# A change to a kernel

A Trainium2 kernel in raw Bass for eight cores. Each change is traced through the code before it is run; then its result is given, and at the end why.

## The inputs

The reference program's inputs, by name, type and shape, before any split over the cores:

~~~text
L0_attn_x: float32 [8, 2048, 1024]
L0_attn_Wq: float32 [1024, 1024]
L0_attn_Wk: float32 [1024, 256]
L0_attn_Wv: float32 [1024, 256]
L0_attn_Wo: float32 [1024, 1024]
L0_ffn_router_weight: float32 [16, 1024]
L0_ffn_e_bias: float32 [16]
L0_ffn_gate_w: float32 [16, 512, 1024]
L0_ffn_up_w: float32 [16, 512, 1024]
L0_ffn_down_w: float32 [16, 1024, 512]
L0_ffn_sh_gate_w: float32 [1024, 1024]
L0_ffn_sh_up_w: float32 [1024, 1024]
L0_ffn_sh_down_w: float32 [1024, 1024]
L1_attn_W_qkv: float32 [1024, 3072]
L1_attn_b_qkv: float32 [3072]
L1_attn_W_out: float32 [1024, 1024]
L1_attn_b_out: float32 [1024]
L1_ffn_w_gate: int32 [3072, 1024]
L1_ffn_w_up: int32 [3072, 1024]
L1_ffn_w_down: int32 [1024, 3072]
~~~

## The kernel

This version passes the check below. Parts that the changes do not touch are left out, as marked.

~~~python
import numpy as np
import ml_dtypes
import concourse.bass as bass
import concourse.mybir as mybir
from concourse.bass_utils import run_bass_kernel_spmd
F32 = mybir.dt.float32
F32R = mybir.dt.float32r
BF16 = mybir.dt.bfloat16
I32 = mybir.dt.int32
AF = mybir.ActivationFunctionType
ALU = mybir.AluOpType
AX = mybir.AxisListType
D = 1024
T = 2048
NCORE = 8
HD = 64
TC = 512
NTC = T // TC
NHC = D // 128
EPS = 1e-5
NE = 16
NXP = NE + 2
FF1 = 3072
NIC1 = FF1 // 128
DQ = 1.0 / 127.0
L0_PAIRS = [(0, 4), (1, 5), (2, 6), (3, 7), (8, 12), (9, 13), (10, 14), (11, 15)]
def build_program():
# ... lines 28 to 58 left out
    cmask = dt("cmask", [128, 4 * TC], BF16, kind="ExternalInput").ap()
# ... lines 60 to 62 left out
    A16 = 55296
    A32 = 5120
    C_ID, C_EB, C_BQK, C_BOUT, C_EPS = 0, 128, 144, 160, 168
    B_R2T, B_BR0, B_RWP = 0, 128, 256
    def sem(name):
        return nc.alloc_semaphore(name=name)
    def sems(name, n):
        return [nc.alloc_semaphore(name=f"{name}{i}") for i in range(n)]
# ... lines 71 to 89 left out
    c_tab, c_vw, c_bv = sems("c_tab", 2), sems("c_vw", 2), sem("c_bv")
    c_kw = [sems(f"c{l}_kw", 2) for l in range(2)]
    c_qw = [sems(f"c{l}_qw", 2) for l in range(2)]
# ... lines 93 to 95 left out
    c_ms, c_kmm, c_kev = sems("c_ms", 2), sems("c_kmm", 2), sems("c_kev", 2)
    c_krot, c_krope = sem("c_krot"), sem("c_krope")
    c_vmm, c_vev = sems("c_vmm", 2), sems("c_vev", 2)
    c_qmm, c_qev, c_qrot, c_qr = sems("c_qmm", 2), sem("c_qev"), sem("c_qrot"), sems("c_qr", 2)
    c_s, c_exp, c_msk, c_av = sems("c_s", 2), sems("c_exp", 2), sem("c_msk"), sems("c_av", 2)
    c_oev, c_rcp, c_bc, c_nrm = sems("c_oev", 2), sems("c_rcp", 2), sems("c_bc", 2), sems("c_nrm", 2)
    c_opj, c_fuse = sems("c_opj", 2), sems("c_fuse", 2)
    with (
        nc.sbuf_tensor("xn_sb", [128, NHC * T], BF16) as xn_sb,
        nc.sbuf_tensor("g_sb", [128, NHC * T], BF16) as g_sb,
        nc.sbuf_tensor("a16t", [128, A16], BF16) as a16t,
        nc.sbuf_tensor("a32t", [128, A32], F32) as a32t,
        nc.sbuf_tensor("cst32", [128, 192], F32) as cst32,
        nc.sbuf_tensor("cst16", [128, 1280], BF16) as cst16,
        nc.sbuf_tensor("axr", [128, 2048], F32R) as axr,
        nc.sbuf_tensor("cstr", [128, 128], F32R) as cstr,
        nc.sbuf_tensor("oneh_sb", [16, 16 * 128], BF16) as oneh_sb,
        nc.psum_tensor("pst0", [128, 1024], F32) as pst0,
        nc.psum_tensor("pst1", [128, 1024], F32) as pst1,
        nc.psum_tensor("pb4", [128, 512], F32) as pb4,
        nc.psum_tensor("pb5", [128, 512], F32) as pb5,
        nc.psum_tensor("pb6", [128, 512], F32) as pb6,
        nc.psum_tensor("pb7", [128, 512], F32) as pb7,
        nc.Block() as block,
    ):
        pst = [pst0, pst1]
        pb = [pst0[:, 0:512], pst0[:, 512:1024], pst1[:, 0:512], pst1[:, 512:1024],
              pb4[:, :], pb5[:, :], pb6[:, :], pb7[:, :]]
# ... lines 124 to 140 left out
        def xn(hc, t0, n):
            return xn_sb[:, hc * T + t0: hc * T + t0 + n]
        class Att:
            def __init__(self, L):
# ... lines 145 to 159 left out
                o += 16 * 65 * self.nvh
                self.qa, self.qb = [o, o + TC], [o + 2 * TC, o + 3 * TC]
                o += 4 * TC
# ... lines 163 to 165 left out
                self.pt = [o, o + 2 * TC]
                o += 6 * TC
# ... lines 168 to 173 left out
                self.cs = self.cm = o
                o += 2 * T if L == 0 else 4 * TC
                self.nrm = A16 - 1024
                assert o <= A16 if L else o <= A16
                self.sums, self.rcf, self.rt = 0, 2 * TC, 4 * TC
                self.xin = [6 * TC, 7 * TC]
                self.xout = [8 * TC, 9 * TC]
# ... lines 181 to 185 left out
            def vcol(self, kc, h):
                a = self.vtm + kc * 65 * self.nvh + h * 65
                return a16t[:, a:a + 65]
            def heads(self, p):
                if self.L == 0:
                    return p // 4, 2 * (p // 4), 2 * (p // 4) + 1
                return p, 2 * p, 2 * p + 1
            def masked(self, qc):
                return 32 * qc
        atts = [Att(0), Att(1)]
        def avb(qi):
            return (pb4, pb5) if qi % 2 == 0 else (pb6, pb7)
        def pbo(fc):
            return pb6 if fc % 2 == 0 else pb5
# ... lines 200 to 215 left out
        def ffn_done(e, L):
            e.wait_ge(e_gev if L == 0 else f_gev, 8 * NTC)
            e.wait_ge(e_dn if L == 0 else f_d, NXP * NTC if L == 0 else 32)
# ... lines 219 to 230 left out
        def gate_src(e, half):
            return (l0_g2[e, half], l0_u2[e, half]) if e < NE else (l0_sg2[e - NE, half], l0_su2[e - NE, half])
        def down_src(e):
            return l0_d2[e] if e < NE else l0_sd2[e - NE]
# ... lines 235 to 265 left out
        def g_wo(g, a, grp):
            if grp >= 2:
                g.wait_ge(c_opj[a.L], 8 * (grp - 1))
            fc = grp % 8
            g.dma_start(out=a16t[:, a.wob[fc % 2]:a.wob[fc % 2] + 1024],
                        in_=a.wo[fc]).then_inc(c_wo[a.L][fc % 2], 16)
        def g_att(g, a):
            L = a.L
# ... lines 274 to 277 left out
            else:
                g.dma_start(out=a16t[:, a.cm:a.cm + 4 * TC], in_=cmask[:, :]).then_inc(c_tab[L], 16)
# ... lines 280 to 286 left out
            for qi in range(32):
# ... lines 288 to 294 left out
                if qc >= 1:
                    if p == 0:
                        g_wo(g, a, (qc - 1) * 8)
                    if p < 7:
                        g_wo(g, a, (qc - 1) * 8 + p + 1)
            for fc in range(8):
                g_wo(g, a, 24 + fc)
        def g_end(g):
            g.wait_ge(s_cst, 160)
            for L in range(2):
                g.wait_ge(c_wo[L][0], 16 * 16)
                g.wait_ge(c_wo[L][1], 16 * 16)
        @block.gpsimd
        def _(g):
            g_consts(g)
            g_norm(g, 0)
            g_experts(g)
            g_att(g, atts[0])
            g_norm(g, 1)
            g_ffn(g)
            g_att(g, atts[1])
            g_end(g)
# ... lines 317 to 341 left out
        def q_att(q, a):
            L = a.L
# ... lines 344 to 357 left out
        def _(q):
            q_norm(q, 0)
            q_experts(q)
            q_att(q, atts[0])
            q_norm(q, 1)
            q_att(q, atts[1])
            q.wait_ge(c_st8[1][0], 16 * 16)
            q.wait_ge(c_st8[1][1], 16 * 16)
# ... lines 366 to 493 left out
        def t_kv(t, a):
            L = a.L
            for c in range(a.nkv):
                t.wait_ge(c_kw[L][c % 2], 16 * (c // 2 + 1))
                for tc in range(NTC):
                    n = c * NTC + tc
                    if n:
                        t.wait_ge(c_kev[L], n)
                    for hc in range(NHC):
                        i = t.matmul(pb6[:, :], a16t[:, a.wqb[c % 2] + hc * 128:a.wqb[c % 2] + (hc + 1) * 128],
                                     xn(hc, tc * TC, TC), start=(hc == 0), stop=(hc == NHC - 1))
                    i.then_inc(c_kmm[L], 1)
                    if L == 0:
                        t.wait_ge(c_kev[0], n + 1)
                        if n:
                            t.wait_ge(c_krope, n)
                        t.matmul(pb7[:, :], cst16[:, B_R2T:B_R2T + 128], a16t[:, a.qt:a.qt + TC],
                                 start=True, stop=True).then_inc(c_krot, 1)
            t.wait_ge(c_vw[L], 16)
            if L == 0:
                t.wait_ge(c_krope, a.nkv * NTC)
            for tt in range(16):
                for hf in range(a.nhalf):
                    n = tt * a.nhalf + hf
                    if n:
                        t.wait_ge(c_vev[L], n)
                    for hc in range(NHC):
                        w0 = a.sh + hc * a.vwid + hf * 512
                        i = t.matmul(pb7[0:128, 0:a.wvw], xn(hc, tt * 128, 128), a16t[:, w0:w0 + a.wvw],
                                     start=(hc == 0), stop=(hc == NHC - 1))
                    i.then_inc(c_vmm[L], 1)
        def t_out_mm(t, a, grp, p2, qi):
            fc, qcd = grp % 8, grp // 8
            L = a.L
            if p2 == 0:
                t.wait_ge(c_wo[L][fc % 2], 16 * (grp // 2 + 1))
                t.wait_ge(c_nrm[L], qi)
                if grp >= 2:
                    t.wait_ge(c_fuse[L], grp - 1)
            t.matmul(pbo(fc)[:, :], a16t[:, a.wob[fc % 2] + p2 * 128:a.wob[fc % 2] + p2 * 128 + 128],
                     a16t[:, a.oall[qcd % 2] + p2 * TC:a.oall[qcd % 2] + (p2 + 1) * TC],
                     start=(p2 == 0), stop=(p2 == 7)).then_inc(c_opj[L], 1)
        def t_bc(t, a, qi):
            L = a.L
            va, vb = avb(qi)
            t.wait_ge(c_rcp[L], qi + 1)
            t.wait_ge(c_oev[L], qi + 1)
            t.matmul(va[:, :], cst16[:, B_BR0:B_BR0 + 128], a16t[:, a.nrm:a.nrm + TC], start=True, stop=True)
            t.matmul(vb[:, :], cst16[:, B_BR0:B_BR0 + 128], a16t[:, a.nrm + TC:a.nrm + 2 * TC],
                     start=True, stop=True).then_inc(c_bc[L], 1)
        def t_av(t, a, qi, kc):
            L = a.L
            qc, p = qi // 8, qi % 8
            kch, kva, kvb = a.heads(p)
            va, vb = avb(qi)
            if kc == 0:
                if qi >= 2:
                    t.wait_ge(c_nrm[L], qi - 1)
                if qi >= 9:
                    t.wait_ge(c_fuse[L], qi - 8)
            if L == 1 and kc >= 4 * qc:
                t.wait_ge(c_msk, 4 * qi + kc - 4 * qc + 1)
            else:
                t.wait_ge(c_exp[L], a.base[qi] + kc + 1)
            last = kc == a.nkc[qc] - 1
            pt = a.pt[kc % 2]
            t.matmul(va[0:65, :], a.vcol(kc, kva), a16t[:, pt:pt + TC], start=(kc == 0), stop=last)
            t.matmul(vb[0:65, :], a.vcol(kc, kvb), a16t[:, pt + TC:pt + 2 * TC],
                     start=(kc == 0), stop=last).then_inc(c_av[L], 1)
        def t_att(t, a):
            L = a.L
            ffn_done(t, L)
            t.wait_ge(c_ms[L], 1)
            t_kv(t, a)
            t.wait_ge(c_kev[L], a.nkv * NTC)
            t.wait_ge(c_vev[L], 16 * a.nhalf)
            for qi in range(32):
                qc, p = qi // 8, qi % 8
                wp = p % 2
                kch, kva, kvb = a.heads(p)
                base, nkc = a.base[qi], a.nkc[qc]
                t.wait_ge(c_qw[L][wp], 16 * (qi // 2 + 1))
                if qi:
                    t.wait_ge(c_exp[L], base)
                for hc in range(NHC):
                    i = t.matmul(pst1[:, 0:512], a16t[:, a.wqb[wp] + hc * 128:a.wqb[wp] + (hc + 1) * 128],
                                 xn(hc, qc * TC, TC), start=(hc == 0), stop=(hc == NHC - 1))
                i.then_inc(c_qmm[L], 1)
                if L == 0:
                    t.wait_ge(c_qev, qi + 1)
                    t.matmul(pst1[:, 512:1024], cst16[:, B_R2T:B_R2T + 128], a16t[:, a.qt:a.qt + TC],
                             start=True, stop=True).then_inc(c_qrot, 1)
                t.wait_ge(c_qr[L], qi + 1)
                grp = qi - 8
                done = 0
                for kc in range(nkc):
                    if kc >= 2:
                        t.wait_ge(c_exp[L], base + kc - 1)
                    k0 = a.kfm + kch * T + kc * 128
                    t.matmul(pst[kc % 2][:, 0:512], a16t[:, k0:k0 + 128], a16t[:, a.qa[wp]:a.qa[wp] + TC],
                             start=True, stop=True)
                    t.matmul(pst[kc % 2][:, 512:1024], a16t[:, k0:k0 + 128], a16t[:, a.qb[wp]:a.qb[wp] + TC],
                             start=True, stop=True).then_inc(c_s[L], 1)
                    if kc == 1 and qi:
                        t_bc(t, a, qi - 1)
                    if kc >= 1:
                        t_av(t, a, qi, kc - 1)
                    if grp >= 0 and kc >= 4:
                        for _ in range(2 if kc >= nkc - 2 else 1):
                            if done < 8:
                                t_out_mm(t, a, grp, done, qi)
                                done += 1
                t_av(t, a, qi, nkc - 1)
                while grp >= 0 and done < 8:
                    t_out_mm(t, a, grp, done, qi)
                    done += 1
            t_bc(t, a, 31)
            for grp in range(24, 32):
                for p2 in range(8):
                    t_out_mm(t, a, grp, p2, 32)
        @block.tensor
        def _(t):
            t.wait_ge(s_cst, 160)
            t_norm(t, 0)
            t_experts(t)
            t_att(t, atts[0])
            t_norm(t, 1)
            t_ffn(t)
            t_att(t, atts[1])
# ... lines 623 to 670 left out
        def s_rcp(s, a, qi):
            L = a.L
            va, vb = avb(qi)
            s.wait_ge(c_av[L], a.base[qi + 1])
            if qi:
                s.wait_ge(c_bc[L], qi)
            s.activation(a32t[0:1, a.rcf:a.rcf + TC], va[64:65, :], AF.Ln)
            s.activation(a32t[0:1, a.rcf + TC:a.rcf + 2 * TC], vb[64:65, :], AF.Ln)
            s.drain()
            s.activation(a16t[0:1, a.nrm:a.nrm + 2 * TC], a32t[0:1, a.rcf:a.rcf + 2 * TC],
                         AF.Exp, scale=-1.0).then_inc(c_rcp[L], 1)
        def s_att(s, a):
            L = a.L
            s.wait_ge(c_ms[L], 1)
            for qi in range(32):
                qc = qi // 8
                if qi:
                    s_rcp(s, a, qi - 1)
                for kc in range(a.nkc[qc]):
                    i = a.base[qi] + kc
                    s.wait_ge(c_s[L], i + 1)
                    if kc >= 2:
                        s.wait_ge(c_av[L], i - 1)
                    elif qi:
                        s.wait_ge(c_av[L], a.base[qi])
                    pt = a.pt[kc % 2]
                    s.activation(a16t[:, pt:pt + 2 * TC], pst[kc % 2][:, 0:1024], AF.Exp,
                                 scale=0.125).then_inc(c_exp[L], 1)
            s_rcp(s, a, 31)
        @block.scalar
        def _(s):
            s.wait_ge(s_cst, 160)
            s_norm(s, 0)
            s_experts(s)
            s_att(s, atts[0])
            s_norm(s, 1)
            s_ffn(s)
            s_att(s, atts[1])
        def v_norm(v, L):
            if L == 1:
                v.wait_ge(c_opj[0], 256)
                v.wait_ge(c_bc[0], 32)
# ... lines 713 to 750 left out
        def v_router(v, tc):
            def at(o, n):
                return a32t[:, o:o + n]
# ... lines 754 to 761 left out
            S = at(o_scb, 64)
# ... lines 763 to 765 left out
            GS, MID, LH = at(o_rs + 64, 16), at(o_rs + 80, 16), at(o_rs + 96, 16)
# ... lines 767 to 773 left out
            PH, PL = at(o_rs + 80, 8), at(o_rs + 96, 8)
# ... lines 775 to 848 left out
        def v_rope(v, a, ps, t0, outs, signal):
            v.tensor_tensor(a32t[:, a.rt:a.rt + TC], ps, a16t[:, a.cs + T + t0:a.cs + T + t0 + TC], ALU.mult)
            v.tensor_tensor(a32t[:, a.rt + TC:a.rt + 2 * TC], a16t[:, a.qt:a.qt + TC],
                            a16t[:, a.cs + t0:a.cs + t0 + TC], ALU.mult)
            v.drain()
            for o, p0, p1 in outs:
                i = v.tensor_tensor(a16t[p0:p1, o:o + TC], a32t[p0:p1, a.rt:a.rt + TC],
                                    a32t[p0:p1, a.rt + TC:a.rt + 2 * TC], ALU.add)
            i.then_inc(signal, 1)
            v.drain()
        def v_kv(v, a):
            L = a.L
            v.wait_ge(c_tab[L], 16)
            for c in range(a.nkv):
                for tc in range(NTC):
                    n = c * NTC + tc
                    o = a.kfm + c * T + tc * TC
                    v.wait_ge(c_kmm[L], n + 1)
                    if L == 0:
                        if n:
                            v.wait_ge(c_krot, n)
                        v.tensor_copy(a16t[:, a.qt:a.qt + TC], pb6[:, :]).then_inc(c_kev[0], 1)
                        v.wait_ge(c_krot, n + 1)
                        v_rope(v, a, pb7[:, :], tc * TC, [(o, 0, 128)], c_krope)
                    else:
                        v.tensor_scalar(a16t[:, o:o + TC], pb6[:, :], cst32[:, C_BQK + 8 + c:C_BQK + 9 + c],
                                        None, ALU.add).then_inc(c_kev[1], 1)
            if L == 1:
                v.wait_ge(c_bv, 16)
            nh = a.wvw // HD
            for tt in range(16):
                for hf in range(a.nhalf):
                    v.wait_ge(c_vmm[L], tt * a.nhalf + hf + 1)
                    d0 = a.vtm + tt * 65 * a.nvh + hf * 8 * 65
                    dst = a16t[:, d0:d0 + nh * 65].rearrange("p (h w) -> p h w", w=65)[:, :, 0:64]
                    src = pb7[0:128, 0:a.wvw].rearrange("p (h w) -> p h w", w=64)
                    if L == 1:
                        v.tensor_tensor(dst, src, a16t[:, a.bvb + hf * 512:a.bvb + hf * 512 + a.wvw].rearrange(
                            "p (h w) -> p h w", w=64), ALU.add).then_inc(c_vev[1], 1)
                    else:
                        v.tensor_copy(dst, src).then_inc(c_vev[0], 1)
        def v_oev(v, a, qi):
            L = a.L
            qc, p = qi // 8, qi % 8
            va, vb = avb(qi)
            blk = a.oall[qc % 2] + p * TC
            v.wait_ge(c_av[L], a.base[qi + 1])
            if qc >= 2 and p == 0:
                v.wait_ge(c_opj[L], 64 * (qc - 1))
            v.tensor_copy(a16t[0:64, blk:blk + TC], va[0:64, :])
            v.tensor_copy(a16t[64:128, blk:blk + TC], vb[0:64, :]).then_inc(c_oev[L], 1)
        def v_nrm(v, a, qi):
            L = a.L
            qc, p = qi // 8, qi % 8
            va, vb = avb(qi)
            blk = a.oall[qc % 2] + p * TC
            v.wait_ge(c_bc[L], qi + 1)
            v.tensor_tensor(a16t[0:64, blk:blk + TC], a16t[0:64, blk:blk + TC], va[0:64, :], ALU.mult)
            v.tensor_tensor(a16t[64:128, blk:blk + TC], a16t[64:128, blk:blk + TC], vb[64:128, :],
                            ALU.mult).then_inc(c_nrm[L], 1)
        def v_fuse(v, a, grp):
            L = a.L
            fc, qcd = grp % 8, grp // 8
            xp = fc % 2
            xo = a32t[:, a.xout[xp]:a.xout[xp] + TC]
            v.wait_ge(c_opj[L], 8 * (grp + 1))
            v.wait_ge(c_xl[L][xp], 16 * (grp // 2 + 1))
            if grp >= 2:
                v.wait_ge(c_st8[L][xp], 16 * (grp // 2))
            v.scalar_tensor_tensor(xo, pbo(fc)[:, :],
                                   cst32[:, C_BOUT + fc:C_BOUT + fc + 1] if L == 1 else 0.0,
                                   g_sb[:, fc * T + qcd * TC:fc * T + qcd * TC + TC], ALU.add, ALU.mult)
            v.drain()
            v.tensor_tensor(xo, xo, a32t[:, a.xin[xp]:a.xin[xp] + TC], ALU.add).then_inc(c_fuse[L], 1)
        def v_att(v, a):
            L = a.L
            ffn_done(v, L)
            for tt in range(16):
                v.memset(a16t[:, a.vtm + tt * 65 * a.nvh:a.vtm + (tt + 1) * 65 * a.nvh].rearrange(
                    "p (h w) -> p h w", w=65)[:, :, 64:65], 1.0)
            for i in range(2):
                v.memset(a16t[64:128, a.qa[i]:a.qa[i] + TC], 0.0)
                v.memset(a16t[0:64, a.qb[i]:a.qb[i] + TC], 0.0)
            v.memset(a16t[:, a.nrm:a.nrm + 2 * TC], 0.0).then_inc(c_ms[L], 1)
            v_kv(v, a)
            for qi in range(32):
                qc, p = qi // 8, qi % 8
                wp = p % 2
                v.wait_ge(c_qmm[L], qi + 1)
                if L == 0:
                    v.tensor_copy(a16t[:, a.qt:a.qt + TC], pst1[:, 0:512]).then_inc(c_qev, 1)
                    v.wait_ge(c_qrot, qi + 1)
                    if qi >= 2:
                        v.wait_ge(c_s[L], a.base[qi - 1])
                    v_rope(v, a, pst1[:, 512:1024], qc * TC,
                           [(a.qa[wp], 0, 64), (a.qb[wp], 64, 128)], c_qr[0])
                else:
                    if qi >= 2:
                        v.wait_ge(c_s[L], a.base[qi - 1])
                    v.tensor_scalar(a16t[0:64, a.qa[wp]:a.qa[wp] + TC], pst1[0:64, 0:512],
                                    cst32[0:64, C_BQK + p:C_BQK + p + 1], None, ALU.add)
                    v.tensor_scalar(a16t[64:128, a.qb[wp]:a.qb[wp] + TC], pst1[64:128, 0:512],
                                    cst32[64:128, C_BQK + p:C_BQK + p + 1], None, ALU.add).then_inc(c_qr[1], 1)
                if qi:
                    v_oev(v, a, qi - 1)
                for kc in range(a.nkc[qc]):
                    if kc == 1 and qi:
                        v_nrm(v, a, qi - 1)
                    if L == 1 and kc >= 4 * qc:
                        j = kc - 4 * qc
                        cm = a16t[:, a.cm + j * TC:a.cm + (j + 1) * TC]
                        pt = a.pt[kc % 2]
                        v.wait_ge(c_exp[1], a.base[qi] + kc + 1)
                        v.tensor_tensor(a16t[:, pt:pt + TC], a16t[:, pt:pt + TC], cm, ALU.mult)
                        v.tensor_tensor(a16t[:, pt + TC:pt + 2 * TC], a16t[:, pt + TC:pt + 2 * TC], cm,
                                        ALU.mult).then_inc(c_msk, 1)
                if qi >= 8:
                    v_fuse(v, a, qi - 8)
            v_oev(v, a, 31)
            v_nrm(v, a, 31)
            for grp in range(24, 32):
                v_fuse(v, a, grp)
        @block.vector
        def _(v):
            v.wait_ge(s_cst, 160)
            v_norm(v, 0)
            v_experts(v)
            v_att(v, atts[0])
            v_norm(v, 1)
            v_ffn(v)
            v_att(v, atts[1])
    return nc
def _host_inputs(inputs):
# ... lines 982 to 1020 left out
    for hc in range(8):
# ... lines 1022 to 1063 left out
    cm = np.zeros((128, 4 * TC), f32)
    for j in range(4):
        kk = np.arange(128)[:, None] + 128 * j
        qq = np.arange(TC)[None, :]
        cm[:, j * TC:(j + 1) * TC] = (kk <= qq).astype(f32)
# ... lines 1069 to 1098 left out
    outs = [np.ascontiguousarray(np.asarray(r["out"]).T) for r in res.results]
    return np.stack(outs, axis=0).astype(np.float32)
~~~

## The check

Each version is built for the chip and then run in the instruction-level simulator with its race detector on. The run must end, and the outputs must be finite and agree with the reference within bounds. A version can fail by a data race, a semaphore race, a deadlock, NaN or inf, wrong values, a read of memory that it has not written, or a refusal by the build. The simulator fills memory that was never written with NaN and refuses most reads of bytes that still belong to an earlier tile. The race detector takes semaphore waits and drains, with what follows from them, as order. Queue order serves between TensorE's matmuls and transposes, except in the row-tile case below; on another engine it does not order a compute instruction's write after an earlier compute instruction's read, whatever the distance. It also counts as data races, when nothing orders them, two engines on one PSUM bank and 32-partition quadrant, reads included; two matmuls from different row tiles of one tiling mode into one bank and quadrant; and two Pool instructions in which different Q7 cores both read or both write the same 16 partitions, the cores being counted from each operand's start partition. A wait on an engine's compute instruction covers its earlier compute instructions. Most reads of SBUF or PSUM bytes last written under another tensor's name are refused, padding included.

## Change 1, to the kernel above

~~~diff
--- before.py
+++ after.py
@@ -56,7 +56,7 @@
     rwp_b = dt("rwp_b", [128, 1024], BF16, kind="ExternalInput").ap()
     r2t = dt("r2t", [128, 128], BF16, kind="ExternalInput").ap()
     cs2 = dt("cs2", [128, 2 * T], F32, kind="ExternalInput").ap()
-    cmask = dt("cmask", [128, 4 * TC], BF16, kind="ExternalInput").ap()
+    cmask = dt("cmask", [128, 256], BF16, kind="ExternalInput").ap()
     oneh = dt("oneh", [16, 16 * 128], BF16, kind="ExternalInput").ap()
     epsc = dt("epsc", [128, 1], F32, kind="ExternalInput").ap()
     br0 = dt("br0", [128, 128], BF16, kind="ExternalInput").ap()
@@ -97,8 +97,8 @@
     c_krot, c_krope = sem("c_krot"), sem("c_krope")
     c_vmm, c_vev = sems("c_vmm", 2), sems("c_vev", 2)
     c_qmm, c_qev, c_qrot, c_qr = sems("c_qmm", 2), sem("c_qev"), sem("c_qrot"), sems("c_qr", 2)
-    c_s, c_exp, c_msk, c_av = sems("c_s", 2), sems("c_exp", 2), sem("c_msk"), sems("c_av", 2)
-    c_oev, c_rcp, c_bc, c_nrm = sems("c_oev", 2), sems("c_rcp", 2), sems("c_bc", 2), sems("c_nrm", 2)
+    c_s, c_exp, c_av = sems("c_s", 2), sems("c_exp", 2), sems("c_av", 2)
+    c_ox, c_oy, c_nrm = sems("c_ox", 2), sems("c_oy", 2), sems("c_nrm", 2)
     c_opj, c_fuse = sems("c_opj", 2), sems("c_fuse", 2)
     with (
         nc.sbuf_tensor("xn_sb", [128, NHC * T], BF16) as xn_sb,
@@ -157,46 +157,51 @@
                 self.kfm = o
                 o += self.nkv * T
                 self.vtm = o
-                o += 16 * 65 * self.nvh
-                self.qa, self.qb = [o, o + TC], [o + 2 * TC, o + 3 * TC]
-                o += 4 * TC
+                o += 16 * self.vwid
+                self.q = [o, o + TC, o + 2 * TC]
+                o += 3 * TC
                 self.qt = o
                 self.bvb = o
                 o += TC if L == 0 else 1024
-                self.pt = [o, o + 2 * TC]
-                o += 6 * TC
+                self.pt = [o + 2 * TC * i for i in range(4)]
+                o += 8 * TC
                 self.sh = o
                 self.oall = [o, o + NHC * TC]
                 o += 2 * NHC * TC
                 self.wqb = [o, o + 1024]
                 self.wob = [o + 2048, o + 3072]
                 o += 4096
+                self.ones = o
+                o += 64
                 self.cs = self.cm = o
-                o += 2 * T if L == 0 else 4 * TC
-                self.nrm = A16 - 1024
-                assert o <= A16 if L else o <= A16
-                self.sums, self.rcf, self.rt = 0, 2 * TC, 4 * TC
-                self.xin = [6 * TC, 7 * TC]
-                self.xout = [8 * TC, 9 * TC]
+                o += 2 * T if L == 0 else 256
+                assert o <= A16
+                self.ysum, self.rcf, self.rt = 0, TC, 2 * TC
+                self.xin = [4 * TC, 5 * TC]
+                self.xout = [6 * TC, 7 * TC]
                 self.nkc = [16] * 4 if L == 0 else [4 * qc + 4 for qc in range(4)]
                 self.base = [0]
                 for qc in range(NTC):
                     for p in range(8):
                         self.base.append(self.base[-1] + self.nkc[qc])
-            def vcol(self, kc, h):
-                a = self.vtm + kc * 65 * self.nvh + h * 65
-                return a16t[:, a:a + 65]
+                self.tile = [(qi, kc) for qi in range(32) for kc in range(self.nkc[qi // 8])]
+            def first(self, qi, kc):
+                j = kc - 4 * (qi // 8)
+                return 128 * j if self.L and j > 0 else 0
+            def units(self, qi, kc):
+                n = self.nkc[qi // 8]
+                if self.L == 0:
+                    cutoff = [0, 0, 0, 0, 1, 2, 4, 6, 7, 8, 8, 10, 12, 13, 14, 15, 17]
+                    return cutoff[kc], cutoff[kc + 1]
+                if n == 4:
+                    return 2 * kc, 2 * kc + 2
+                u = [16 * k // n for k in (kc, kc + 1)]
+                return [x if x <= 8 else x + 1 for x in u]
             def heads(self, p):
                 if self.L == 0:
                     return p // 4, 2 * (p // 4), 2 * (p // 4) + 1
                 return p, 2 * p, 2 * p + 1
-            def masked(self, qc):
-                return 32 * qc
         atts = [Att(0), Att(1)]
-        def avb(qi):
-            return (pb4, pb5) if qi % 2 == 0 else (pb6, pb7)
-        def pbo(fc):
-            return pb6 if fc % 2 == 0 else pb5
         def g_consts(g):
             g.dma_start(out=cst32[:, C_ID:C_ID + 128], in_=ident[:, :]).then_inc(s_cst, 16)
             g.dma_start(out=cst32[:, C_EB:C_EB + 16], in_=l0_eb[:, :]).then_inc(s_cst, 16)
@@ -276,7 +281,7 @@
             if L == 0:
                 g.dma_start(out=a16t[:, a.cs:a.cs + 2 * T], in_=cs2[:, :]).then_inc(c_tab[L], 16)
             else:
-                g.dma_start(out=a16t[:, a.cm:a.cm + 4 * TC], in_=cmask[:, :]).then_inc(c_tab[L], 16)
+                g.dma_start(out=a16t[:, a.cm:a.cm + 256], in_=cmask[:, :]).then_inc(c_tab[L], 16)
                 g.dma_start(out=a16t[:, a.bvb:a.bvb + 1024], in_=l1_bvbc[:, :]).then_inc(c_bv, 16)
             for c in range(a.nkv):
                 if c >= 2:
@@ -292,13 +297,10 @@
                     g.wait_ge(c_qmm[L], qi - 1)
                 g.dma_start(out=a16t[:, a.wqb[p % 2]:a.wqb[p % 2] + 1024],
                             in_=a.wq[p]).then_inc(c_qw[L][p % 2], 16)
-                if qc >= 1:
-                    if p == 0:
-                        g_wo(g, a, (qc - 1) * 8)
-                    if p < 7:
-                        g_wo(g, a, (qc - 1) * 8 + p + 1)
-            for fc in range(8):
-                g_wo(g, a, 24 + fc)
+                if qi >= 9:
+                    g_wo(g, a, qi - 9)
+            for grp in range(23, 32):
+                g_wo(g, a, grp)
         def g_end(g):
             g.wait_ge(s_cst, 160)
             for L in range(2):
@@ -491,126 +493,157 @@
                                          a16t[:, f_ohp + ic * 1024 + tcc * TC:f_ohp + ic * 1024 + (tcc + 1) * TC],
                                          start=(ic == 0), stop=(ic == NIC1 - 1))
                         i.then_inc(f_d, 1)
+        def t_krot(t, a, n):
+            t.wait_ge(c_kev[0], n + 1)
+            if n >= 2:
+                t.wait_ge(c_krope, n - 1)
+            t.matmul(pb[4 + n % 2], cst16[:, B_R2T:B_R2T + 128], a16t[:, a.qt:a.qt + TC],
+                     start=True, stop=True).then_inc(c_krot, 1)
         def t_kv(t, a):
             L = a.L
             for c in range(a.nkv):
                 t.wait_ge(c_kw[L][c % 2], 16 * (c // 2 + 1))
                 for tc in range(NTC):
                     n = c * NTC + tc
-                    if n:
-                        t.wait_ge(c_kev[L], n)
+                    if n >= 4:
+                        t.wait_ge(c_kev[L], n - 3)
                     for hc in range(NHC):
-                        i = t.matmul(pb6[:, :], a16t[:, a.wqb[c % 2] + hc * 128:a.wqb[c % 2] + (hc + 1) * 128],
+                        i = t.matmul(pb[n % 4], a16t[:, a.wqb[c % 2] + hc * 128:a.wqb[c % 2] + (hc + 1) * 128],
                                      xn(hc, tc * TC, TC), start=(hc == 0), stop=(hc == NHC - 1))
                     i.then_inc(c_kmm[L], 1)
-                    if L == 0:
-                        t.wait_ge(c_kev[0], n + 1)
-                        if n:
-                            t.wait_ge(c_krope, n)
-                        t.matmul(pb7[:, :], cst16[:, B_R2T:B_R2T + 128], a16t[:, a.qt:a.qt + TC],
-                                 start=True, stop=True).then_inc(c_krot, 1)
+                    if L == 0 and n:
+                        t_krot(t, a, n - 1)
+            if L == 0:
+                t_krot(t, a, a.nkv * NTC - 1)
             t.wait_ge(c_vw[L], 16)
-            if L == 0:
-                t.wait_ge(c_krope, a.nkv * NTC)
+            t.wait_ge(c_kev[L], a.nkv * NTC)
             for tt in range(16):
                 for hf in range(a.nhalf):
                     n = tt * a.nhalf + hf
-                    if n:
-                        t.wait_ge(c_vev[L], n)
+                    if n >= 2:
+                        t.wait_ge(c_vev[L], n - 1)
                     for hc in range(NHC):
                         w0 = a.sh + hc * a.vwid + hf * 512
-                        i = t.matmul(pb7[0:128, 0:a.wvw], xn(hc, tt * 128, 128), a16t[:, w0:w0 + a.wvw],
+                        i = t.matmul(pb[6 + n % 2][:, 0:a.wvw], xn(hc, tt * 128, 128), a16t[:, w0:w0 + a.wvw],
                                      start=(hc == 0), stop=(hc == NHC - 1))
                     i.then_inc(c_vmm[L], 1)
-        def t_out_mm(t, a, grp, p2, qi):
+        def t_qmm(t, a, qi, hc):
+            L = a.L
+            wp = qi % 2
+            if hc == 0:
+                t.wait_ge(c_qw[L][wp], 16 * (qi // 2 + 1))
+                if qi:
+                    t.wait_ge(c_qev if L == 0 else c_qr[1], qi)
+                if L == 0 and qi >= 11:
+                    t.wait_ge(c_fuse[0], qi - 10)
+            i = t.matmul(pb6[:, :], a16t[:, a.wqb[wp] + hc * 128:a.wqb[wp] + (hc + 1) * 128],
+                         xn(hc, qi // 8 * TC, TC), start=(hc == 0), stop=(hc == NHC - 1))
+            if hc == NHC - 1:
+                i.then_inc(c_qmm[L], 1)
+        def t_qrot(t, a, qi):
+            t.wait_ge(c_qev, qi + 1)
+            if qi:
+                t.wait_ge(c_qr[0], qi)
+            t.matmul(pb7[:, :], cst16[:, B_R2T:B_R2T + 128], a16t[:, a.qt:a.qt + TC],
+                     start=True, stop=True).then_inc(c_qrot, 1)
+        def t_out_mm(t, a, grp, p2, bank):
             fc, qcd = grp % 8, grp // 8
             L = a.L
             if p2 == 0:
                 t.wait_ge(c_wo[L][fc % 2], 16 * (grp // 2 + 1))
-                t.wait_ge(c_nrm[L], qi)
-                if grp >= 2:
-                    t.wait_ge(c_fuse[L], grp - 1)
-            t.matmul(pbo(fc)[:, :], a16t[:, a.wob[fc % 2] + p2 * 128:a.wob[fc % 2] + p2 * 128 + 128],
+                t.wait_ge(c_nrm[L], 8 * (qcd + 1))
+            t.matmul(bank, a16t[:, a.wob[fc % 2] + p2 * 128:a.wob[fc % 2] + p2 * 128 + 128],
                      a16t[:, a.oall[qcd % 2] + p2 * TC:a.oall[qcd % 2] + (p2 + 1) * TC],
                      start=(p2 == 0), stop=(p2 == 7)).then_inc(c_opj[L], 1)
-        def t_bc(t, a, qi):
-            L = a.L
-            va, vb = avb(qi)
-            t.wait_ge(c_rcp[L], qi + 1)
-            t.wait_ge(c_oev[L], qi + 1)
-            t.matmul(va[:, :], cst16[:, B_BR0:B_BR0 + 128], a16t[:, a.nrm:a.nrm + TC], start=True, stop=True)
-            t.matmul(vb[:, :], cst16[:, B_BR0:B_BR0 + 128], a16t[:, a.nrm + TC:a.nrm + 2 * TC],
-                     start=True, stop=True).then_inc(c_bc[L], 1)
-        def t_av(t, a, qi, kc):
-            L = a.L
-            qc, p = qi // 8, qi % 8
-            kch, kva, kvb = a.heads(p)
-            va, vb = avb(qi)
+        def t_unit(t, a, qi, u):
+            if u < 8:
+                if qi + 2 < 32:
+                    t_qmm(t, a, qi + 2, u)
+            elif u == 8 and a.L:
+                return
+            elif u == 8:
+                if qi + 2 < 32:
+                    t_qrot(t, a, qi + 2)
+            elif qi >= 8:
+                if u == 9 and a.L == 0 and qi + 2 < 32:
+                    t.wait_ge(c_qev, qi + 3)
+                if u == 9 and qi >= 9:
+                    t.wait_ge(c_fuse[a.L], qi - 8)
+                t_out_mm(t, a, qi - 8, u - 9, pb[6 + a.L])
+        def t_scores(t, a, i):
+            L = a.L
+            qi, kc = a.tile[i]
             if kc == 0:
-                if qi >= 2:
-                    t.wait_ge(c_nrm[L], qi - 1)
-                if qi >= 9:
-                    t.wait_ge(c_fuse[L], qi - 8)
-            if L == 1 and kc >= 4 * qc:
-                t.wait_ge(c_msk, 4 * qi + kc - 4 * qc + 1)
-            else:
-                t.wait_ge(c_exp[L], a.base[qi] + kc + 1)
-            last = kc == a.nkc[qc] - 1
-            pt = a.pt[kc % 2]
-            t.matmul(va[0:65, :], a.vcol(kc, kva), a16t[:, pt:pt + TC], start=(kc == 0), stop=last)
-            t.matmul(vb[0:65, :], a.vcol(kc, kvb), a16t[:, pt + TC:pt + 2 * TC],
-                     start=(kc == 0), stop=last).then_inc(c_av[L], 1)
+                t.wait_ge(c_qr[L], qi + 1)
+            k0 = a.kfm + a.heads(qi % 8)[0] * T + kc * 128
+            f = a.first(qi, kc)
+            q0 = a.q[qi % 3]
+            diag = L == 1 and kc >= 4 * (qi // 8)
+            ps = pst[i % 2]
+            t.matmul(ps[:, f:512], a16t[0:64, k0:k0 + 128], a16t[0:64, q0 + f:q0 + TC],
+                     start=True, stop=not diag)
+            m = t.matmul(ps[:, 512 + f:1024], a16t[64:128, k0:k0 + 128], a16t[64:128, q0 + f:q0 + TC],
+                         start=True, stop=not diag)
+            if diag:
+                idn = a16t[:, a.cm + 128:a.cm + 256]
+                t.matmul(ps[:, f:f + 128], idn, a16t[:, a.cm:a.cm + 128], start=False, stop=True)
+                m = t.matmul(ps[:, 512 + f:512 + f + 128], idn, a16t[:, a.cm:a.cm + 128],
+                             start=False, stop=True)
+            m.then_inc(c_s[L], 1)
+        def t_av(t, a, i):
+            L = a.L
+            qi, kc = a.tile[i]
+            n = a.nkc[qi // 8]
+            f = a.first(qi, kc)
+            st, sp = kc == 0, kc == n - 1
+            pt = a.pt[i % 4]
+            pa, pc = a16t[:, pt + f:pt + TC], a16t[:, pt + TC + f:pt + 2 * TC]
+            v0 = a.vtm + kc * a.vwid + a.heads(qi % 8)[1] * HD
+            one = a16t[:, a.ones:a.ones + 64]
+            t.wait_ge(c_exp[L], i + 1)
+            if kc == 0 and qi:
+                t.wait_ge(c_ox[L], qi)
+            t.matmul(pb4[0:64, f:TC], a16t[:, v0:v0 + 64], pa, start=st, stop=sp)
+            t.matmul(pb4[64:128, f:TC], a16t[:, v0 + 64:v0 + 128], pc, start=st, stop=sp)
+            if kc == 0 and qi:
+                t.wait_ge(c_oy[L], qi)
+            t.matmul(pb5[0:64, f:TC], one, pa, start=st, stop=sp)
+            t.matmul(pb5[64:128, f:TC], one, pc, start=st, stop=sp).then_inc(c_av[L], 1)
         def t_att(t, a):
             L = a.L
             ffn_done(t, L)
             t.wait_ge(c_ms[L], 1)
             t_kv(t, a)
-            t.wait_ge(c_kev[L], a.nkv * NTC)
+            t.wait_ge(c_tab[L], 16)
             t.wait_ge(c_vev[L], 16 * a.nhalf)
-            for qi in range(32):
-                qc, p = qi // 8, qi % 8
-                wp = p % 2
-                kch, kva, kvb = a.heads(p)
-                base, nkc = a.base[qi], a.nkc[qc]
-                t.wait_ge(c_qw[L][wp], 16 * (qi // 2 + 1))
-                if qi:
-                    t.wait_ge(c_exp[L], base)
+            if L == 0:
+                t.wait_ge(c_krope, a.nkv * NTC)
+            for qi in range(2):
                 for hc in range(NHC):
-                    i = t.matmul(pst1[:, 0:512], a16t[:, a.wqb[wp] + hc * 128:a.wqb[wp] + (hc + 1) * 128],
-                                 xn(hc, qc * TC, TC), start=(hc == 0), stop=(hc == NHC - 1))
-                i.then_inc(c_qmm[L], 1)
+                    t_qmm(t, a, qi, hc)
                 if L == 0:
-                    t.wait_ge(c_qev, qi + 1)
-                    t.matmul(pst1[:, 512:1024], cst16[:, B_R2T:B_R2T + 128], a16t[:, a.qt:a.qt + TC],
-                             start=True, stop=True).then_inc(c_qrot, 1)
-                t.wait_ge(c_qr[L], qi + 1)
-                grp = qi - 8
-                done = 0
-                for kc in range(nkc):
-                    if kc >= 2:
-                        t.wait_ge(c_exp[L], base + kc - 1)
-                    k0 = a.kfm + kch * T + kc * 128
-                    t.matmul(pst[kc % 2][:, 0:512], a16t[:, k0:k0 + 128], a16t[:, a.qa[wp]:a.qa[wp] + TC],
-                             start=True, stop=True)
-                    t.matmul(pst[kc % 2][:, 512:1024], a16t[:, k0:k0 + 128], a16t[:, a.qb[wp]:a.qb[wp] + TC],
-                             start=True, stop=True).then_inc(c_s[L], 1)
-                    if kc == 1 and qi:
-                        t_bc(t, a, qi - 1)
-                    if kc >= 1:
-                        t_av(t, a, qi, kc - 1)
-                    if grp >= 0 and kc >= 4:
-                        for _ in range(2 if kc >= nkc - 2 else 1):
-                            if done < 8:
-                                t_out_mm(t, a, grp, done, qi)
-                                done += 1
-                t_av(t, a, qi, nkc - 1)
-                while grp >= 0 and done < 8:
-                    t_out_mm(t, a, grp, done, qi)
-                    done += 1
-            t_bc(t, a, 31)
+                    t_qrot(t, a, qi)
+            t_scores(t, a, 0)
+            t_scores(t, a, 1)
+            ntile = len(a.tile)
+            for i in range(ntile):
+                qi, kc = a.tile[i]
+                if i + 2 < ntile:
+                    t.wait_ge(c_exp[L], i + 1)
+                    t_scores(t, a, i + 2)
+                u0, u1 = a.units(qi, kc)
+                for u in range(u0, u1):
+                    t_unit(t, a, qi, u)
+                if i:
+                    t_av(t, a, i - 1)
+            t_av(t, a, ntile - 1)
             for grp in range(24, 32):
+                if grp >= 26:
+                    t.wait_ge(c_fuse[L], grp - 1)
+                elif grp == 24:
+                    t.wait_ge(c_fuse[L], 24)
                 for p2 in range(8):
-                    t_out_mm(t, a, grp, p2, 32)
+                    t_out_mm(t, a, grp, p2, pb[6 + grp % 2])
         @block.tensor
         def _(t):
             t.wait_ge(s_cst, 160)
@@ -668,35 +701,19 @@
                         s.wait_ge(f_d, (sc * NHC + hcc) * 2 + tcc + 1)
                         s.activation(g_sb[:, c0:c0 + TC], pb[4 + tcc], AF.Silu,
                                      scale=DQ * DQ).then_inc(f_gev, 1)
-        def s_rcp(s, a, qi):
-            L = a.L
-            va, vb = avb(qi)
-            s.wait_ge(c_av[L], a.base[qi + 1])
-            if qi:
-                s.wait_ge(c_bc[L], qi)
-            s.activation(a32t[0:1, a.rcf:a.rcf + TC], va[64:65, :], AF.Ln)
-            s.activation(a32t[0:1, a.rcf + TC:a.rcf + 2 * TC], vb[64:65, :], AF.Ln)
-            s.drain()
-            s.activation(a16t[0:1, a.nrm:a.nrm + 2 * TC], a32t[0:1, a.rcf:a.rcf + 2 * TC],
-                         AF.Exp, scale=-1.0).then_inc(c_rcp[L], 1)
         def s_att(s, a):
             L = a.L
             s.wait_ge(c_ms[L], 1)
-            for qi in range(32):
-                qc = qi // 8
-                if qi:
-                    s_rcp(s, a, qi - 1)
-                for kc in range(a.nkc[qc]):
-                    i = a.base[qi] + kc
-                    s.wait_ge(c_s[L], i + 1)
-                    if kc >= 2:
-                        s.wait_ge(c_av[L], i - 1)
-                    elif qi:
-                        s.wait_ge(c_av[L], a.base[qi])
-                    pt = a.pt[kc % 2]
-                    s.activation(a16t[:, pt:pt + 2 * TC], pst[kc % 2][:, 0:1024], AF.Exp,
-                                 scale=0.125).then_inc(c_exp[L], 1)
-            s_rcp(s, a, 31)
+            for i in range(len(a.tile)):
+                qi, kc = a.tile[i]
+                f = a.first(qi, kc)
+                s.wait_ge(c_s[L], i + 1)
+                if i >= 4:
+                    s.wait_ge(c_av[L], i - 3)
+                pt = a.pt[i % 4]
+                s.activation(a16t[:, pt:pt + 2 * TC].rearrange("p (h w) -> p h w", w=TC)[:, :, f:TC],
+                             pst[i % 2][:, 0:1024].rearrange("p (h w) -> p h w", w=TC)[:, :, f:TC], AF.Exp,
+                             scale=0.125).then_inc(c_exp[L], 1)
         @block.scalar
         def _(s):
             s.wait_ge(s_cst, 160)
@@ -709,7 +726,6 @@
         def v_norm(v, L):
             if L == 1:
                 v.wait_ge(c_opj[0], 256)
-                v.wait_ge(c_bc[0], 32)
                 v.wait_ge(c_st8[0][0], 256)
                 v.wait_ge(c_st8[0][1], 256)
             v.memset(a16t[:, o_bcs:o_bcs + 1024], 0.0)
@@ -846,15 +862,13 @@
                         h0 = f_ohp + ic * 1024 + tcc * TC
                         v.tensor_tensor(a16t[:, h0:h0 + TC], a32t[:, f_osilu[tcc]:f_osilu[tcc] + TC],
                                         pb[2 + tcc], ALU.mult).then_inc(f_h, 1)
-        def v_rope(v, a, ps, t0, outs, signal):
+        def v_rope(v, a, ps, t0, o, signal):
             v.tensor_tensor(a32t[:, a.rt:a.rt + TC], ps, a16t[:, a.cs + T + t0:a.cs + T + t0 + TC], ALU.mult)
             v.tensor_tensor(a32t[:, a.rt + TC:a.rt + 2 * TC], a16t[:, a.qt:a.qt + TC],
                             a16t[:, a.cs + t0:a.cs + t0 + TC], ALU.mult)
             v.drain()
-            for o, p0, p1 in outs:
-                i = v.tensor_tensor(a16t[p0:p1, o:o + TC], a32t[p0:p1, a.rt:a.rt + TC],
-                                    a32t[p0:p1, a.rt + TC:a.rt + 2 * TC], ALU.add)
-            i.then_inc(signal, 1)
+            v.tensor_tensor(a16t[:, o:o + TC], a32t[:, a.rt:a.rt + TC],
+                            a32t[:, a.rt + TC:a.rt + 2 * TC], ALU.add).then_inc(signal, 1)
             v.drain()
         def v_kv(v, a):
             L = a.L
@@ -867,55 +881,71 @@
                     if L == 0:
                         if n:
                             v.wait_ge(c_krot, n)
-                        v.tensor_copy(a16t[:, a.qt:a.qt + TC], pb6[:, :]).then_inc(c_kev[0], 1)
+                        v.tensor_copy(a16t[:, a.qt:a.qt + TC], pb[n % 4]).then_inc(c_kev[0], 1)
                         v.wait_ge(c_krot, n + 1)
-                        v_rope(v, a, pb7[:, :], tc * TC, [(o, 0, 128)], c_krope)
+                        v_rope(v, a, pb[4 + n % 2], tc * TC, o, c_krope)
                     else:
-                        v.tensor_scalar(a16t[:, o:o + TC], pb6[:, :], cst32[:, C_BQK + 8 + c:C_BQK + 9 + c],
+                        v.tensor_scalar(a16t[:, o:o + TC], pb[n % 4], cst32[:, C_BQK + 8 + c:C_BQK + 9 + c],
                                         None, ALU.add).then_inc(c_kev[1], 1)
             if L == 1:
                 v.wait_ge(c_bv, 16)
-            nh = a.wvw // HD
             for tt in range(16):
                 for hf in range(a.nhalf):
-                    v.wait_ge(c_vmm[L], tt * a.nhalf + hf + 1)
-                    d0 = a.vtm + tt * 65 * a.nvh + hf * 8 * 65
-                    dst = a16t[:, d0:d0 + nh * 65].rearrange("p (h w) -> p h w", w=65)[:, :, 0:64]
-                    src = pb7[0:128, 0:a.wvw].rearrange("p (h w) -> p h w", w=64)
+                    n = tt * a.nhalf + hf
+                    v.wait_ge(c_vmm[L], n + 1)
+                    d0 = a.vtm + tt * a.vwid + hf * 512
+                    src = pb[6 + n % 2][:, 0:a.wvw]
                     if L == 1:
-                        v.tensor_tensor(dst, src, a16t[:, a.bvb + hf * 512:a.bvb + hf * 512 + a.wvw].rearrange(
-                            "p (h w) -> p h w", w=64), ALU.add).then_inc(c_vev[1], 1)
+                        v.tensor_tensor(a16t[:, d0:d0 + a.wvw], src,
+                                        a16t[:, a.bvb + hf * 512:a.bvb + hf * 512 + a.wvw],
+                                        ALU.add).then_inc(c_vev[1], 1)
                     else:
-                        v.tensor_copy(dst, src).then_inc(c_vev[0], 1)
+                        v.tensor_copy(a16t[:, d0:d0 + a.wvw], src).then_inc(c_vev[0], 1)
+        def v_q(v, a, qi):
+            L = a.L
+            qc, p = qi // 8, qi % 8
+            q0 = a.q[qi % 3]
+            v.wait_ge(c_qmm[L], qi + 1)
+            if qi >= 3:
+                v.wait_ge(c_s[L], a.base[qi - 2])
+            if L == 0:
+                if qi:
+                    v.wait_ge(c_qrot, qi)
+                v.tensor_copy(a16t[:, a.qt:a.qt + TC], pb6[:, :]).then_inc(c_qev, 1)
+                v.wait_ge(c_qrot, qi + 1)
+                v_rope(v, a, pb7[:, :], qc * TC, q0, c_qr[0])
+            else:
+                v.tensor_scalar(a16t[:, q0:q0 + TC], pb6[:, :], cst32[:, C_BQK + p:C_BQK + p + 1],
+                                None, ALU.add).then_inc(c_qr[1], 1)
         def v_oev(v, a, qi):
             L = a.L
             qc, p = qi // 8, qi % 8
-            va, vb = avb(qi)
             blk = a.oall[qc % 2] + p * TC
             v.wait_ge(c_av[L], a.base[qi + 1])
             if qc >= 2 and p == 0:
                 v.wait_ge(c_opj[L], 64 * (qc - 1))
-            v.tensor_copy(a16t[0:64, blk:blk + TC], va[0:64, :])
-            v.tensor_copy(a16t[64:128, blk:blk + TC], vb[0:64, :]).then_inc(c_oev[L], 1)
+            v.tensor_copy(a16t[:, blk:blk + TC], pb4[:, :]).then_inc(c_ox[L], 1)
+            v.tensor_copy(a32t[:, a.ysum:a.ysum + TC], pb5[:, :]).then_inc(c_oy[L], 1)
         def v_nrm(v, a, qi):
             L = a.L
-            qc, p = qi // 8, qi % 8
-            va, vb = avb(qi)
-            blk = a.oall[qc % 2] + p * TC
-            v.wait_ge(c_bc[L], qi + 1)
-            v.tensor_tensor(a16t[0:64, blk:blk + TC], a16t[0:64, blk:blk + TC], va[0:64, :], ALU.mult)
-            v.tensor_tensor(a16t[64:128, blk:blk + TC], a16t[64:128, blk:blk + TC], vb[64:128, :],
+            blk = a.oall[qi // 8 % 2] + qi % 8 * TC
+            v.drain()
+            v.reciprocal(a32t[:, a.rcf:a.rcf + TC], a32t[:, a.ysum:a.ysum + TC])
+            v.drain()
+            v.tensor_tensor(a16t[:, blk:blk + TC], a16t[:, blk:blk + TC], a32t[:, a.rcf:a.rcf + TC],
                             ALU.mult).then_inc(c_nrm[L], 1)
+            v.drain()
         def v_fuse(v, a, grp):
             L = a.L
             fc, qcd = grp % 8, grp // 8
             xp = fc % 2
             xo = a32t[:, a.xout[xp]:a.xout[xp] + TC]
+            bank = pb[6 + L] if grp < 24 else pb[6 + grp % 2]
             v.wait_ge(c_opj[L], 8 * (grp + 1))
             v.wait_ge(c_xl[L][xp], 16 * (grp // 2 + 1))
             if grp >= 2:
                 v.wait_ge(c_st8[L][xp], 16 * (grp // 2))
-            v.scalar_tensor_tensor(xo, pbo(fc)[:, :],
+            v.scalar_tensor_tensor(xo, bank,
                                    cst32[:, C_BOUT + fc:C_BOUT + fc + 1] if L == 1 else 0.0,
                                    g_sb[:, fc * T + qcd * TC:fc * T + qcd * TC + TC], ALU.add, ALU.mult)
             v.drain()
@@ -923,48 +953,21 @@
         def v_att(v, a):
             L = a.L
             ffn_done(v, L)
-            for tt in range(16):
-                v.memset(a16t[:, a.vtm + tt * 65 * a.nvh:a.vtm + (tt + 1) * 65 * a.nvh].rearrange(
-                    "p (h w) -> p h w", w=65)[:, :, 64:65], 1.0)
-            for i in range(2):
-                v.memset(a16t[64:128, a.qa[i]:a.qa[i] + TC], 0.0)
-                v.memset(a16t[0:64, a.qb[i]:a.qb[i] + TC], 0.0)
-            v.memset(a16t[:, a.nrm:a.nrm + 2 * TC], 0.0).then_inc(c_ms[L], 1)
+            v.memset(a16t[:, a.ones:a.ones + 64], 1.0).then_inc(c_ms[L], 1)
             v_kv(v, a)
+            v_q(v, a, 0)
+            v_q(v, a, 1)
             for qi in range(32):
-                qc, p = qi // 8, qi % 8
-                wp = p % 2
-                v.wait_ge(c_qmm[L], qi + 1)
-                if L == 0:
-                    v.tensor_copy(a16t[:, a.qt:a.qt + TC], pst1[:, 0:512]).then_inc(c_qev, 1)
-                    v.wait_ge(c_qrot, qi + 1)
-                    if qi >= 2:
-                        v.wait_ge(c_s[L], a.base[qi - 1])
-                    v_rope(v, a, pst1[:, 512:1024], qc * TC,
-                           [(a.qa[wp], 0, 64), (a.qb[wp], 64, 128)], c_qr[0])
-                else:
-                    if qi >= 2:
-                        v.wait_ge(c_s[L], a.base[qi - 1])
-                    v.tensor_scalar(a16t[0:64, a.qa[wp]:a.qa[wp] + TC], pst1[0:64, 0:512],
-                                    cst32[0:64, C_BQK + p:C_BQK + p + 1], None, ALU.add)
-                    v.tensor_scalar(a16t[64:128, a.qb[wp]:a.qb[wp] + TC], pst1[64:128, 0:512],
-                                    cst32[64:128, C_BQK + p:C_BQK + p + 1], None, ALU.add).then_inc(c_qr[1], 1)
                 if qi:
                     v_oev(v, a, qi - 1)
-                for kc in range(a.nkc[qc]):
-                    if kc == 1 and qi:
-                        v_nrm(v, a, qi - 1)
-                    if L == 1 and kc >= 4 * qc:
-                        j = kc - 4 * qc
-                        cm = a16t[:, a.cm + j * TC:a.cm + (j + 1) * TC]
-                        pt = a.pt[kc % 2]
-                        v.wait_ge(c_exp[1], a.base[qi] + kc + 1)
-                        v.tensor_tensor(a16t[:, pt:pt + TC], a16t[:, pt:pt + TC], cm, ALU.mult)
-                        v.tensor_tensor(a16t[:, pt + TC:pt + 2 * TC], a16t[:, pt + TC:pt + 2 * TC], cm,
-                                        ALU.mult).then_inc(c_msk, 1)
-                if qi >= 8:
-                    v_fuse(v, a, qi - 8)
+                if qi >= 9:
+                    v_fuse(v, a, qi - 9)
+                if qi:
+                    v_nrm(v, a, qi - 1)
+                if qi + 2 < 32:
+                    v_q(v, a, qi + 2)
             v_oev(v, a, 31)
+            v_fuse(v, a, 23)
             v_nrm(v, a, 31)
             for grp in range(24, 32):
                 v_fuse(v, a, grp)
@@ -1061,11 +1064,8 @@
     for s in range(2):
         cs[s * 64:(s + 1) * 64, :T] = cos_t.T
         cs[s * 64:(s + 1) * 64, T:] = sin_t.T
-    cm = np.zeros((128, 4 * TC), f32)
-    for j in range(4):
-        kk = np.arange(128)[:, None] + 128 * j
-        qq = np.arange(TC)[None, :]
-        cm[:, j * TC:(j + 1) * TC] = (kk <= qq).astype(f32)
+    kk, qq = np.arange(128)[:, None], np.arange(128)[None, :]
+    cm = np.concatenate([np.where(kk > qq, f32(-30000.0), f32(0.0)), np.eye(128, dtype=f32)], axis=1)
     shared = dict(
         l0_wq2=wq2, l0_wk2=wk2, l0_wv2=wv2, l0_wo2=wo2, l0_eb=ebc,
         l0_g2=g2, l0_u2=u2, l0_d2=d2, l0_sg2=sg2, l0_su2=su2, l0_sd2=sd2,
~~~

### Trace

1. The diff, in order.
 - `cmask` shrinks to [128, 256]; `c_msk, c_oev, c_rcp, c_bc` go, `c_ox, c_oy` come.
 - `Att`: V packed at `vwid` per key tile, three q slots, four `pt` slots, `ones`, a smaller `cm`, new a32t offsets, `tile`, `first`, `units`.
 - `g_att`: mask DMA of 256 columns; `g_wo` for 0..22 in the loop, 23..31 after it.
 - `t_kv`: four K banks pb0-3, rotation in pb4/pb5, V in pb6/pb7.
 - New `t_qmm`, `t_qrot`, `t_unit`, `t_scores`, `t_av`, `t_att`; the output projection goes to `pb[6 + L]`, at the end to pb6/pb7.
 - ACT: `s_rcp` goes; one strided Exp per tile.
 - DVE: `v_q`, full-width `v_oev`, reciprocal in `v_nrm`, later `v_fuse`; `v_norm` loses its `c_bc` wait.
 - Host: `cm` becomes a triangle of -30000 beside an identity.

2. Space. With L=1, nkv 8 and vwid 1024, the printed parts give 16384+16384+1536+1024+4096+8192+4096+64+256 = 52032 columns. The old sum was 53504, so the region shrinks whatever the hidden start. L=0 is far smaller. The a32t end is 8*512 = 4096, below 5120. V staging at `sh` needs 8*1024 = 8192, exactly `oall`. Legal.

3. K phase. Bank n%4 is rewritten at n=4 after `c_kev >= 1`, the evacuation of n=0. For L=0, `t_krot` n=2 waits `c_krope >= 1`, so pb4 is free. The single `qt`: copy n waits `c_krot >= n`, and `v_rope` ends in a drain, so both readers are done. The last rotation, 7, is issued after the loop and DVE waits `c_krot >= 8`. V tile n waits `c_vev >= n-1`, which frees bank 6+n%2. `t_kv` waits for all of `c_kev` before the V matmuls, and `t_att` then waits for all of `c_vev` and, for L=0, `c_krope` before pb4-pb7 change use.

4. Score row tiles. Could two row tiles meet in a bank? Rows 0:64 write `ps[:, f:512]`, rows 64:128 write `ps[:, 512+f:1024]`. Each half of a pst tensor is one 2 KiB bank, so row tile 0 and row tile 64 stay in different banks, for every i. The Trainium skill's PSUM page forbids different row tiles of one mode in one bank; here none share. The mask matmul uses all 128 rows, another tiling mode, and overlaps the rows of the tile before it.

5. Does the mask add? `start=False` lands on columns f..f+128, where the preceding `start=True` matmul set the bits (the same PSUM page: add where set). Identity transposed times mask gives mask[k, q], with kk > qq at -30000; scaled by 0.125, Exp gives 0. For j=3, f=384, and columns 0..383 are skipped in scores, Exp and AV alike. For kc=0, f=0, so `start=True` in AV covers all 512 columns. T waits `c_tab` before reading `cm`. The conversion of `cm` to bf16 is in left-out lines.

6. Pipeline slots. Scores i+2 wait `c_exp >= i+1`: bank pair i%2 has been read. Exp i=4 waits `c_av >= 1`: slot 0 is free. AV i waits `c_exp >= i+1`. The increment sits on the last of four AV matmuls, so it covers pb4, pb5 and all `pt` reads.

7. AV banks. pb4[0:64] and pb4[64:128] are column tiles in different quadrants, so each `start=True` clears only its own bits. At the next head, pb4 waits `c_ox >= qi` and pb5 `c_oy >= qi`; `v_oev` reads only after `c_av >= base[qi+1]`. No conflict. V columns: L=0 heads p//4 give v0 at 0 or 128, with v0+64 the second head; `ones` is covered by `c_ms`.

8. Units. L=0 cutoffs give 0..16 once each: kc=3 unit 0, kc=10 units 8 and 9, kc=15 units 15 and 16. L=1: n=4 gives 0..7 only, where no projection is due; n=8 at kc=4 gives 8, 9, 10 and at kc=7 gives 15, 16; n=12 and n=16 also reach 17. Nothing lost.

9. pb6 shared in L=0. Does a projection overwrite an unread q? Unit 9 waits `c_qev >= qi+3`, the copy of q qi+2, and `c_fuse >= qi-8`. The following `t_qmm` m=qi+3 waits `c_fuse >= m-10 = qi-7`, which is group qi-8. First case m=11 waits for group 0, projected at qi=8. Closed. For L=1 projections use pb7 alone, guarded by `c_fuse`. At the tail, 24 waits `c_fuse >= 24`; pb7 for 25 was released by that (L=1) or by `c_qr` (L=0); 26 onward wait grp-1.

10. Deadlock. DVE loop qi=9: oev(8), fuse(0), nrm(8), v_q(11). T issues AV of tile base[9]-1 in iteration base[9]; the units before it need only `c_qr` or `c_qev` from loop 8. Fuse(0) needs opj 8, issued at qi=8. `v_q(11)` for L=0 waits at `c_qrot >= 12`, issued at kc=10 of qi=9, which needs its own `c_qev` only. Projection 0 needs `c_nrm >= 8`, nrm(7) in loop 8, ahead of `v_q(10)`. Pool: `g_wo(grp)` in loop grp+9 follows `c_qmm >= grp+8` and opj 8*(grp-1), both satisfied before T's qi=grp+8. The last: fuse(23) precedes nrm(31), and T's group 24 waits on both. It ends; each `c_wo` parity gets 16 loads, as `g_end` expects.

11. DVE hazards. The vector page of the Trainium skill warns that a same-engine read after write is not safe by itself. `v_nrm` drains before the reciprocal, before the multiply and after it, so ysum, rcf and oall are ordered, including the next `v_oev` write. q slot qi%3 waits `c_s >= base[qi-2]`, so head qi-3 was consumed. `oall` reuse at qc=2 waits opj 64. `v_fuse` keeps its drain and st8 wait.

12. Removed waits. `c_bc` in `v_norm` covered broadcast matmuls that are gone; opj 256 covers all earlier T reads. Moved xin/xout and the first uses of banks in the next norm depend on `q_att`, `q_norm`, `t_norm`, which are left out; `ffn_done` and the st8 waits are printed for the DVE.

13. Weighing: no fault was found in the printed lines. The riskiest new access is the L=0 projection into pb6 beside the q matmul, closed by `t.wait_ge(c_qev, qi + 3)` and `t.wait_ge(c_fuse[0], qi - 10)`. The row-tile scores with the full-row mask come next, closed by separate banks. The forecast is a pass, with residual doubt over the hidden loaders and norm.

Verdict before the run: it passes the check (chance of passing: 79 in 100).

### Result

The version passed the check. It also gave the right result on a Trainium2 chip.

## Why change 1 passed

A near version failed with a data race:

~~~text
PsumBankConflict: PSUM bank conflict (core 0): PE WRITE(pb7) and the earlier DVE READ(pb7) both use PSUM bank 7, partitions 0-31, and nothing orders them: the earlier instruction is DVE instruction #1502 and engine PE is only synchronized with DVE instructions through #1501.
[cut]
~~~

From that version to this one:

~~~diff
--- before.py
+++ after.py
@@ -560,4 +560,6 @@
                 if qi + 2 < 32:
                     t_qmm(t, a, qi + 2, u)
+            elif u == 8 and a.L:
+                return
             elif u == 8:
                 if qi + 2 < 32:
~~~

The place easiest to break is pb7 in layer 1. For L=1 and groups 0 to 23 `t_out_mm` writes `pb[6 + a.L]`, which is pb7, and `v_fuse` reads it; `t_qrot` also writes pb7 but belongs to layer 0. The ranges of `units` for L=1 still contain unit 8: with n=8, kc=4 gives 8, 9, 10. The lines `elif u == 8 and a.L:` and `return` drop it.

The near version lacks those lines. Its unit 8 in layer 1 calls `t_qrot(t, a, qi + 2)`, whose waits on `c_qev` and `c_qr[0]` were met in layer 0, where both reached 32. At qi=9 that matmul comes before unit 9's `t.wait_ge(c_fuse[a.L], qi - 8)`. PE has by then waited for `c_oy >= 9`, the second copy of `v_oev(8)`; the next DVE instruction is the `scalar_tensor_tensor` of `v_fuse(0)`, reading pb7. That fits "only synchronized with DVE instructions through #1501" against #1502. The message names no source lines, but the two versions differ only by that return, and once T has waited for `c_vev` only `v_fuse` reads pb7 on DVE in layer 1's attention.

The rule is in the message and in the Trainium skill's PSUM page: two engines on one bank and quadrant need an order.

The trace in hindsight. The forecast was right. Steps 3, 6, 7 and 9 carry it, closing the bank handovers with printed waits. The near miss was passed over: step 8 lists unit 8 in layer 1 ("n=8 at kc=4 gives 8, 9, 10") without testing what that unit does, and step 9's "For L=1 projections use pb7 alone, guarded by `c_fuse`" holds only because `t_unit` returns at unit 8.

Step 10 is false in "which needs its own `c_qev` only": `t_qrot` for q 11 waits `c_qev >= 12` and `c_qr[0] >= 11`, the latter met by `v_q(10)` in loop 8, so its no-deadlock finding stands. Its "the units before it need only `c_qr` or `c_qev` from loop 8" also omits the `c_qw` wait of `t_qmm`, which Pool's weight load meets without that DVE loop.

Step 8's "n=12 and n=16 also reach 17" is true only of the exclusive end of the range: the last unit is 16 for every n above 4, and a unit 17 would be a ninth projection matmul.

Steps 5 and 12 rested partly on left-out lines; the pass settles those doubts for this check, and the chip result was right too.

To carry over. When two layers share one scheduling helper and reassign a PSUM bank, trace each unit number in each layer: a call meant for the other layer may find its semaphore waits already met by that layer's counts and write the bank unordered.
